# A change to a kernel

A Trainium2 kernel in raw Bass. Each change is traced through the code before it is run; then its result is given, and at the end why.

## The kernel

This version passes the check below. Parts that the changes do not touch are left out, as marked.

~~~python
from contextlib import ExitStack
import concourse.bass as bass
from concourse import mybir
ALU = mybir.AluOpType
ACT = mybir.ActivationFunctionType
F32 = mybir.dt.float32
BF16 = mybir.dt.bfloat16
I32 = mybir.dt.int32
AX = mybir.AxisListType.X
DVE = (mybir.EngineType.DVE,)
PE = (mybir.EngineType.PE,)
SP = (mybir.EngineType.SP,)
P = 128
U = 5
# ... lines 15 to 17 left out
def gps_layer(nc, x, src, dst, edge_weight, gnn_W, gnn_b, Wq, Wk, Wv, Wm, W1, W2, g1, b1, g2, b2,
              gate_w, gate_b, ew1, ew2, ew3, out):
    N, C = x.shape
    KC = C // P
    NT = -(-N // P)
    LAST = N - (NT - 1) * P
    TURNS = NT // U
    E = src.shape[0]
    NG = 10
    GE = -(-E // (P * NG))
    COLS = GE * NG
    ALL_COLS = GE * (NG + 2)
    FULL = E // COLS
    REST = E - FULL * COLS
    GT = GE
    BINS = NT
    CROSS = BINS - 1
    FIELDS = 3
# ... lines 36 to 45 left out
    NE = gate_w.shape[1]
    EH = ew1.shape[2]
    EHC = EH // P
    ETILES = (2 * N + NE * (P - 1)) // P
    HD = C // HEADS
    HPC = P // HD
    WS = 4
    assert NT == U * TURNS and NG % 2 == 0 and FULL < P and ETILES % WS == 0
# ... lines 54 to 60 stand in the diff
        def sem(name):
            return ctx.enter_context(nc.semaphore(name))
        xnT = sb("xnT", [P, KC, NT * P])
        agg = sb("agg", [P, NT, C])
        arena = sb("arena", [P, 2 * GT * C])
        rows = [arena[:, h * GT * C:(h + 1) * GT * C].rearrange("p (t c) -> p t c", c=C) for h in range(2)]
        xn = arena[:, 0:NT * C].rearrange("p (t c) -> p t c", c=C)
        ident = sb("ident", [P, P])
        iota = sb("iota", [P, P])
        before = sb("before", [P, P])
        after = sb("after", [P, P])
# ... lines 72 to 84 left out
        g2r = sb("g2r", [P, C])
        gate_row = sb("gate_row", [P, NE])
        KV = sb("KV", [P, KC, P + 1])
        KVd = sb("KVd", [P, KC, P + HPC])
# ... lines 89 to 95 stand in the diff
        tiny = sb("tiny", [P, 8, 32])
        epsc = sb("epsc", [P, 1])
        start_space = logits[:, :, :].rearrange("p t e -> p (t e)")
        x_stat = start_space[:, 0:8 * NT].rearrange("p (t s) -> p t s", s=8)
        x_root = start_space[:, 8 * NT:10 * NT].rearrange("p (a t) -> p a t", a=2)
        stat = sb("stat", [P, 3, U, 10])
        edge_i = sb("edge_i", [P, 2, ALL_COLS], I32)
        edge = sb("edge", [P, FIELDS, ALL_COLS])
# ... lines 104 to 127 left out
        def ring(width, slots_=U, start=None):
            if start is not None:
                at[0] = start
            a = arena[:, at[0]:at[0] + slots_ * width].rearrange("p (s c) -> p s c", c=width)
            at[0] += slots_ * width
            return a
        y_ring = ring(C, 2 * U, GT * C)
        k_neg = ring(C)
        keys_of = ring(C)
        assert at[0] <= 2 * GT * C
        tok = ring(C, U, 0)
        feat = ring(C)
        neg = ring(C)
        wide = ring(2 * C)
        n3 = ring(C)
        n3T = ring(C, 2)
        assert at[0] <= 2 * GT * C
# ... lines 145 to 151 stand in the diff
        e_w1, e_w2, e_w3 = ([a[:, b:b + n] for a in e_slots]
                            for b, n in ((0, KC * EH), (KC * EH, KC * EH), (2 * KC * EH, EHC * C)))
        e_end = at[0] + (WS - 1) * slot_size
        e_x = e_space[:, slot_size:slot_size + WS * C].rearrange("p (s c) -> p s c", c=C)
        assert e_end + NT * P <= 2 * GT * C
# ... lines 157 to 167 stand in the diff
            for s in shape:
                n *= s
            a = arena[:, r_at[0]:r_at[0] + n]
            r_at[0] += n
# ... lines 172 to 175 left out
        bank = [psum[:, i * 512:(i + 1) * 512] for i in range(8)]
# ... lines 177 to 179 left out
        edges_padded, edges_loaded, weights_loaded, first_weights, zero_pad = sem("edges_padded"), sem("edges_loaded"), sem("weights_loaded"), sem("first_weights"), sem("zero_pad")
        consts_ready, var_ready, std_ready, xn_ready, y_stored = sem("consts_ready"), sem("var_ready"), sem("std_ready"), sem("xn_ready"), [sem(f"y_stored{h}") for h in range(2)]
        x_loaded = [sem(f"x_loaded{i}") for i in range(TURNS)]
        gnn_turned, gnnT_ready = sem("gnn_turned"), sem("gnnT_ready")
        xn_turned, xnT_kept, ky_made, y_kept, k_exp, k_ready = sem("xn_turned"), sem("xnT_kept"), sem("ky_made"), sem("y_kept"), sem("k_exp"), sem("k_ready")
        xk_added, xk_ready, kv_made, kvd_ready = sem("xk_added"), sem("xk_ready"), sem("kv_made"), sem("kvd_ready")
        base_ready, biases_loaded = sem("base_ready"), sem("biases_loaded")
        counts_ready, prefix_ready, record_ready, reordered, list_ready = sem("counts_ready"), sem("prefix_ready"), sem("record_ready"), sem("reordered"), sem("list_ready")
        hot_ready, met, evicted, scaled, cross_ready = sem("hot_ready"), sem("met"), sem("evicted"), sem("scaled"), sem("cross_ready")
        gathered = [[sem(f"gathered{h}_{q}") for q in range(ROW_BATCHES)] for h in range(2)]
        places_ready, slot_hot_ready = sem("places_ready"), sem("slot_hot_ready")
        ring_q, ring_qneg, ring_qexp, ring_qelu = sem("ring_q"), sem("ring_qneg"), sem("ring_qexp"), sem("ring_qelu")
        ring_att, ring_msg, ring_msgT, ring_msgT_sb = sem("ring_att"), sem("ring_msg"), sem("ring_msgT"), sem("ring_msgT_sb")
        ring_mm, ring_n1, ring_n1T, ring_n1T_sb = sem("ring_mm"), sem("ring_n1"), sem("ring_n1T"), sem("ring_n1T_sb")
        ring_h, ring_h_sb, ring_h2, ring_h2_read = sem("ring_h"), sem("ring_h_sb"), sem("ring_h2"), sem("ring_h2_read")
        ring_x1 = sem("ring_x1")
        ring_n3, n3_stored, ring_n3T, ring_n3T_sb, ring_gate, logits_made = sem("ring_n3"), sem("n3_stored"), sem("ring_n3T"), sem("ring_n3T_sb"), sem("ring_gate"), sem("logits_made")
        ring_var = [sem(f"ring_var{n}") for n in range(3)]
        ring_std = [sem(f"ring_std{n}") for n in range(3)]
        logits_neg, exp_ready, choice_counts, choice_prefix, slots_ready = sem("logits_neg"), sem("exp_ready"), sem("choice_counts"), sem("choice_prefix"), sem("slots_ready")
        etiles_made, row_numbers, tile_numbers = sem("etiles_made"), sem("row_numbers"), sem("tile_numbers")
        places_made, tokens_summed, tokens_ready = sem("places_made"), sem("tokens_summed"), sem("tokens_ready")
        e_weights = [sem(f"e_weights{s}") for s in range(WS)]
# ... lines 203 to 210 stand in the diff
            return t + 1
        def tile_of(a, i, j):
            return a[:].rearrange("p (a b) c -> p a b c", b=U)[:, bass.ds(i, 1), j, :].rearrange("p a c -> p (a c)")
        def xnT_of(k, i, j):
            return xnT[:, k, :].rearrange("p (a b c) -> p a b c", b=U, c=P)[:, bass.ds(i, 1), j, :].rearrange("p a c -> p (a c)")
        def edges_of(a, g):
            return a.rearrange("p (g c) -> p g c", c=GE)[:, bass.ds(g, 1), :].rearrange("p g c -> p (g c)")
# ... lines 218 to 224 left out
        def _(sp):
            sp.sem_inc(n3_stored, 16)
            def load_x(i):
                if i < TURNS - 1:
                    sp.dma_start(agg[:, i * U:(i + 1) * U, :], x_tiles[:, i * U:(i + 1) * U, :]).then_inc(x_loaded[i], 16)
                else:
                    sp.dma_start(agg[:, NT - U:NT - 1, :], x_tiles[:, NT - U:NT - 1, :]).then_inc(x_loaded[i], 16)
                    sp.wait_ge(zero_pad, 1)
                    sp.dma_start(agg[0:LAST, NT - 1, :], x[(NT - 1) * P:N, :]).then_inc(x_loaded[i], 16)
            load_x(0)
            sp.wait_ge(edges_padded, 1)
            for a, b in ((edge_i[:, 0, :], src), (edge_i[:, 1, :], dst), (edge[:, 2, :], edge_weight)):
                sp.dma_start(a[0:FULL, 0:COLS], b[0:FULL * COLS].rearrange("(p c) -> p c", c=COLS)).then_inc(edges_loaded, 16)
                sp.dma_start(a[FULL:FULL + 1, 0:REST], b[FULL * COLS:E].rearrange("(p c) -> p c", p=1)).then_inc(edges_loaded, 16)
            for i in range(1, TURNS):
                load_x(i)
            chunks = "(k p) n -> p k n"
            for a, b in ((gnn_raw[:, :, :], gnn_W), (wky[:, :, 0:C], Wk), (wv[:, :, :], Wv)):
                sp.dma_start(a, b.rearrange(chunks, p=P)).then_inc(first_weights, 16)
            for a, b in ((bias_row[:, 0, :], b2), (bias_row[:, 1, :], gnn_b)):
                sp.dma_start(a, b.rearrange("(a c) -> a c", a=1).to_broadcast([P, C])).then_inc(biases_loaded, 16)
            loads = [(wq[:, :, :], Wq.rearrange(chunks, p=P)), (wm[:, :, :], Wm.rearrange(chunks, p=P)),
                     (w1[:, :, :], W1.rearrange(chunks, p=P)),
                     (w2[:, :, :], W2.rearrange(chunks, p=P)), (gw[:, :, :], gate_w.rearrange(chunks, p=P)),
                     (g2r[:, :], g2.rearrange("(a c) -> a c", a=1).to_broadcast([P, C])),
                     (gate_row[:, :], gate_b.rearrange("(a c) -> a c", a=1).to_broadcast([P, NE]))]
            for a, b in loads:
                sp.dma_start(a, b).then_inc(weights_loaded, 16)
            with nc.allow_non_contiguous_dma(reason="two short columns"):
                for k in range(KC):
                    sp.dma_start(g1c[:, k:k + 1], g1[k * P:(k + 1) * P].rearrange("(p a) -> p a", a=1)).then_inc(weights_loaded, 16)
                    sp.dma_start(b1c[:, k:k + 1], b1[k * P:(k + 1) * P].rearrange("(p a) -> p a", a=1)).then_inc(weights_loaded, 16)
            y_tiles = y_rows[0:(NT - 1) * P, :].rearrange("(t p) c -> p t c", p=P)
            for i in range(TURNS):
                sp.wait_ge(y_kept, (i + 1) * U)
                half = (i % 2) * U
                if i < TURNS - 1:
                    sp.dma_start(y_tiles[:, i * U:(i + 1) * U, :], y_ring[:, half:half + U, :]).then_inc(y_stored[i % 2], 16)
                else:
# ... lines 264 to 282 stand in the diff
                return nc.values_load(owner[0:1, :].rearrange("p (a b) -> p a b", b=WS)[:, bass.ds(q, 1), s], engines=SP,
                                   min_val=0, max_val=NE - 1,
                                   skip_runtime_bounds_check_because="it is a minimum with NE - 1 of a count")
            def e_load_weights(e, s, kinds):
                for w, b, k in kinds:
                    sp.dma_start(w[s].rearrange("p (k n) -> p k n", k=k),
                                 b.rearrange("e (k p) n -> e p k n", p=P)[bass.ds(e, 1), :, :, :].rearrange("e p k n -> (e p) k n"))\
                        .then_inc(e_weights[s], 16)
            up, down = ((e_w1, ew1, KC), (e_w2, ew2, KC)), ((e_w3, ew3, EHC),)
            sp.wait_ge(slots_ready, 1)
            sp.wait_ge(n3_stored, 16 + 16 * TURNS + 16)
# ... lines 294 to 300 stand in the diff
                    n = q * WS + s
                    e = e_owner(q, s)
                    sp.wait_ge(e_h2, n - WS + 3)
                    sp.nop(nofuse=True)
                    e_load_weights(e, s, up)
# ... lines 306 to 319 stand in the diff
                act.sem_inc(s, U)
            act.sem_inc(e_silu, 2)
            act.wait_ge(consts_ready, 1)
            def x_roots(i):
# ... lines 324 to 326 left out
            def slot_hot(g, k):
# ... lines 328 to 330 left out
                if k >= 2 or not isinstance(g, int) or g >= 1:
                    act.wait_ge(reordered, g * CHUNKS + k - 1)
                    act.nop(nofuse=True)
                for c in range(CH):
                    act.activation(in_slot[k % 2][:, c, :], iota[:, :], ACT.Abs, bias=place_f[:, k * CH + c:k * CH + c + 1])
# ... lines 336 to 343 left out
            def cross_nodes(g, h):
                act.wait_ge(list_ready, g + 1)
                act.nop(nofuse=True)
                _, col_of = nc.values_load_multi_w_load_instructions(
                    cross_col[h][0:1, :], engines=(mybir.EngineType.Activation,), min_val=0, max_val=GT,
                    skip_runtime_bounds_check_because="tiles are clipped when the list is made")
                for b in range(CROSS):
                    last = act.activation(cross_node[h][:, b:b + 1], node[h][:, bass.ds(col_of[b], 1)], ACT.Copy)
# ... lines 352 to 417 left out
            act.wait_ge(evicted, RING + NG * UNITS)
            def q_exp(i, j):
                act.wait_ge(ring_qneg, ready(i * U + j))
                act.nop(nofuse=True)
                act.activation(neg[:, j, :], neg[:, j, :], ACT.Exp).then_inc(ring_qexp, 1)
            def copy_out(i, j, produced, b, to, done):
                act.wait_ge(produced, ready(i * U + j))
                act.nop(nofuse=True)
                act.activation(to, bank[b][:, 0:C], ACT.Copy).then_inc(done, 1)
            def n3_turned(i, j):
                copy_out(i, j, ring_n3T, 5 + j % 2, n3T[:, j % 2, :], ring_n3T_sb)
            def std(n, i, j):
                act.wait_ge(ring_var[n], ready(i * U + j))
                act.nop(nofuse=True)
                act.activation(stat[:, n, j, 8:9], stat[:, n, j, 7:8], ACT.Sqrt, bias=epsc[:, 0:1]).then_inc(ring_std[n], 1)
            def n1_turned(i, j):
                act.wait_ge(ring_n1T, ready(i * U + j))
# ... lines 435 to 439 left out
            def hidden(i, j):
                act.wait_ge(ring_h, ready(i * U + j))
# ... lines 442 to 468 left out
            for j in range(U + 1):
                if j < U:
                    std(2, TURNS - 1, j)
                if j >= 1:
                    n3_turned(TURNS - 1, j - 1)
            act.wait_ge(logits_neg, 1)
            act.activation(logits[:, :, :], logits[:, :, :], ACT.Exp).then_inc(exp_ready, 1)
            for c in range(2):
                act.wait_ge(etiles_made, c + 1)
                act.activation(numbered[:, c, :, 0, :], in_etile[:, c, :, :], ACT.Copy, scale=token[:, 0, 0:1]).then_inc(row_numbers, 1)
            act.preload_act_table(ACT.Silu)
            with act.Fori(0, ETILES // 2) as i:
                for h in range(2):
                    n = 2 * i + h
                    act.wait_ge(e_h1, n + 3)
                    act.wait_ge(e_hidden, n + 1)
# ... lines 485 to 487 left out
        def _(pool):
            pool.memset(edge_i[:, :, :], 0)
            pool.memset(edge[:, 2, :], 0.0)
            pool.drain().then_inc(edges_padded, 1)
            pool.memset(agg[:, NT - 1, :], 0.0)
# ... lines 493 to 504 left out
            pool.affine_select(out=ident[:, :], in_=ident[:, :], compare_op=ALU.not_equal, fill=1.0, base=0,
                               pattern=[[-1, P]], channel_multiplier=1)
            pool.affine_select(out=before[:, :], in_=before[:, :], compare_op=ALU.is_gt, fill=0.0, base=0,
                               pattern=[[1, P]], channel_multiplier=-1)
            pool.affine_select(out=after[:, :], in_=after[:, :], compare_op=ALU.is_gt, fill=0.0, base=0,
                               pattern=[[-1, P]], channel_multiplier=1)
            pool.affine_select(out=valid[:, NT - 1:NT], in_=valid[:, NT - 1:NT], compare_op=ALU.is_gt, fill=0.0, base=LAST,
                               pattern=[[0, 1]], channel_multiplier=-1)
            pool.iota(iota[:, :], [[1, P]], base=0, channel_multiplier=0, allow_small_or_imprecise_dtypes=True)
            pool.iota(tile_start[:, :], [[P, GT]], base=0, channel_multiplier=0, allow_small_or_imprecise_dtypes=True)
# ... lines 515 to 522 stand in the diff
                own = slice(i * U, (i + 1) * U)
                pool.wait_ge(xn_ready, i + 1)
                pool.tensor_tensor(agg[:, own, :], agg[:, own, :], xn[:, own, :], ALU.add)
                pool.drain()
                pool.tensor_tensor(agg[:, own, :], agg[:, own, :], bias_row[:, 0, :].unsqueeze(1).to_broadcast([P, U, C]), ALU.add)
            pool.drain().then_inc(base_ready, 1)
            def gather(g, h):
                pool.wait_ge(list_ready, g + 1)
                pool.nop(nofuse=True)
                for t in range(GT):
                    pool.indirect_dma_start(rows[h][:, t, :], None, y_rows,
                                            bass.IndirectOffsetOnAxis(ap=gather_i[h][:, t:t + 1], axis=0)).then_inc(gathered[h][t // HB], 16)
            pool.wait_ge(xk_added, NT)
            pool.wait_ge(y_stored[0], 64)
            pool.wait_ge(y_stored[1], 32)
            gather(0, 0)
            gather(1, 1)
            with pool.Fori(0, NG // 2 - 1) as i:
                for h in range(2):
                    gather(2 * i + h + 2, h)
# ... lines 543 to 569 stand in the diff
                pe.sem_inc(s, U)
            for s in (e_turned, e_h1, e_h2, e_out):
                pe.sem_inc(s, 2)
            def turn(j, a, b=None):
                for k in range(KC):
                    last = pe.transpose(bank[j if b is None else b][:, k * P:(k + 1) * P], a[:, j, k * P:(k + 1) * P], ident[:, :])
# ... lines 576 to 582 left out
            def prefix(g):
                pe.wait_ge(counts_ready, g + 1)
                pe.nop(nofuse=True)
                if not isinstance(g, int) or g >= 1:
                    pe.wait_ge(list_ready, g)
# ... lines 588 to 619 left out
            def sum_xk(i):
                for j in range(U):
                    t = i * U + j
                    pe.wait_ge(k_ready, t + 1)
                    tokens = P if t < NT - 1 else LAST
# ... lines 625 to 687 left out
            pe.wait_ge(evicted, RING + NG * UNITS)
# ... lines 689 to 697 left out
            def attend(i, j):
                pe.wait_ge(ring_qelu, ready(i * U + j))
# ... lines 700 to 704 left out
            def turn_msg(i, j):
                pe.wait_ge(ring_msg, ready(i * U + j))
                pe.nop(nofuse=True)
                turn(j, tok).then_inc(ring_msgT, 1)
            def merge(i, j):
                pe.wait_ge(ring_msgT_sb, ready(i * U + j))
                pe.nop(nofuse=True)
                project(j, wm, C).then_inc(ring_mm, 1)
            def turn_n1(i, j):
                pe.wait_ge(ring_n1, ready(i * U + j))
                pe.nop(nofuse=True)
                turn(j, tok).then_inc(ring_n1T, 1)
            def hidden(i, j):
                pe.wait_ge(ring_n1T_sb, ready(i * U + j))
# ... lines 719 to 725 left out
            def hidden_down(i, j):
                pe.wait_ge(ring_h_sb, ready(i * U + j))
# ... lines 728 to 732 left out
            def turn_n3(i, j):
                pe.wait_ge(ring_n3, ready(i * U + j))
                pe.nop(nofuse=True)
                turn(j, n3, 5 + j % 2).then_inc(ring_n3T, 1)
            def gate(i, j):
                pe.wait_ge(ring_n3T_sb, ready(i * U + j))
# ... lines 739 to 744 left out
            def dense(i, past):
                for j in range(U):
                    query(i, j)
                if past is not None:
# ... lines 749 to 757 left out
                for j in range(U):
# ... lines 759 to 761 left out
                    if past is not None:
# ... lines 763 to 768 left out
            with pe.Fori(1, TURNS) as i:
                dense(i, i - 1)
            for step, j in ((turn_n3, 0), (turn_n3, 1), (gate, 0), (turn_n3, 2), (gate, 1), (turn_n3, 3), (gate, 2),
                            (turn_n3, 4), (gate, 3), (gate, 4)):
                step(TURNS - 1, j)
# ... lines 774 to 776 left out
            for c in range(2):
                for s in (places_made, row_numbers, tile_numbers):
                    pe.wait_ge(s, c + 1)
                for t in range(NT):
                    tokens = P if t < NT - 1 else LAST
                    last = pe.matmul(bank[6][:, 0:2 * ETILES], in_place[0:tokens, c, t, :],
# ... lines 783 to 796 stand in the diff
                pe.wait_ge(e_feat, n + 1)
                pe.nop(nofuse=True)
                for k in range(KC):
                    last = pe.transpose(bank[4 + h][:, k * P:(k + 1) * P], e_x[:, s, k * P:(k + 1) * P], ident[:, :])
                last.then_inc(e_turned, 1)
            def e_up(n, q, s):
                h = s % 2
                pe.wait_ge(e_feat, n + 3)
                pe.wait_ge(e_weights[s], 48 * q + 48)
                pe.wait_ge(e_hidden, n + 1)
                pe.nop(nofuse=True)
                for b, w, done in ((h, e_w1, e_h1), (2 + h, e_w2, e_h2)):
                    for m in range(EHC):
                        for k in range(KC):
                            last = pe.matmul(bank[b][:, m * P:(m + 1) * P], w[s][:, k * EH + m * P:k * EH + (m + 1) * P],
                                             e_xT[:, h, k * P:(k + 1) * P], start=(k == 0), stop=(k == KC - 1))
                    last.then_inc(done, 1)
# ... lines 814 to 820 stand in the diff
                                     start=(k == 0), stop=(k == EHC - 1))
                last.then_inc(e_out, 1)
            e_turn(0, 0, 0)
            e_up(0, 0, 0)
            e_turn(1, 0, 1)
            with pe.Fori(0, ETILES // WS - 1) as q:
                for s in range(WS):
                    e_up(q * WS + s + 1, q + (s + 1) // WS, (s + 1) % WS)
                    e_turn(q * WS + s + 2, q + (s + 2) // WS, (s + 2) % WS)
                    e_down(q * WS + s, s)
            q = ETILES // WS - 1
            for s in range(WS):
                if s + 1 < WS:
                    e_up(q * WS + s + 1, q, s + 1)
                if s + 2 < WS:
                    e_turn(q * WS + s + 2, q, s + 2)
                e_down(q * WS + s, s)
        @block.vector
        def _(dve):
            for s in (ring_qneg, ring_qelu, ring_msg, ring_n1, ring_h2_read, ring_x1, ring_n3, *ring_var):
# ... lines 841 to 848 stand in the diff
                    dve.bn_stats(x_stat[:, t, 0:6], agg[:, t, :])
                dve.drain()
                for t in range(i * U, (i + 1) * U):
                    last = dve.bn_aggr(x_stat[:, t, 6:8], x_stat[:, t, 0:6])
                last.then_inc(var_ready, 1)
            def x_norm(i):
# ... lines 855 to 858 left out
                for t in range(i * U, (i + 1) * U):
                    last = dve.tensor_scalar(xn[:, t, :], agg[:, t, :], x_stat[:, t, 6:7], x_root[:, 1, t:t + 1],
                                             ALU.subtract, ALU.mult)
                last.then_inc(xn_ready, 1)
            def count_bins(g):
                dve.tensor_tensor(in_bin[:, :, :], edges_of(bin_f, g).unsqueeze(1).to_broadcast([P, BINS, GE]),
                                  iota[:, 0:BINS].unsqueeze(2).to_broadcast([P, BINS, GE]), ALU.is_equal)
                dve.drain()
                flat = in_bin[:, :, :].rearrange("p b c -> p (b c)")
                dve.tensor_tensor_scan(count[:, 1:1 + BINS * GE], flat, flat, 0.0, ALU.add, ALU.max).then_inc(counts_ready, 1)
            def find_places(g):
# ... lines 870 to 872 left out
                dve.scalar_tensor_tensor(places, cross_before.unsqueeze(2).to_broadcast([P, BINS, GE]), -1.0, places,
                                         ALU.add, ALU.add)
                dve.tensor_copy(ends[:, :], ends_col)
                dve.drain()
                dve.tensor_tensor(places, places, in_bin[:, :, :], ALU.mult)
                dve.tensor_scalar(meets[:, :], tile_start[:, :], ends[:, 0:1], None, ALU.is_ge)
                dve.drain()
                with nc.allow_low_precision(reason="each sum is one whole number and zeros"):
                    dve.tensor_reduce(place_i[:, 0, :], places.rearrange("p b c -> p c b"), AX, ALU.add)
# ... lines 882 to 885 left out
                dve.tensor_scalar(place_f[:, :], place_i[:, 2, :], -1.0, None, ALU.mult).then_inc(places_ready, 1)
            def make_records(g, k):
# ... lines 888 to 896 left out
                dve.tensor_tensor(record[k % 2][:, :, :, :], in_tile[:, :, :].unsqueeze(2).to_broadcast([P, CH, FIELDS, GT]),
                                  fields.unsqueeze(3).to_broadcast([P, CH, FIELDS, GT]), ALU.mult).then_inc(record_ready, 1)
            def make_list(g, h):
# ... lines 900 to 917 left out
                dve.drain().then_inc(list_ready, 1)
            def keys(i):
                for j in range(U):
# ... lines 921 to 924 left out
                    dve.scalar_tensor_tensor(keys_of[:, j, :], bank[j][:, 0:C], 0.0, k_neg[:, j, :], ALU.max, ALU.add).then_inc(k_ready, 1)
# ... lines 926 to 975 left out
            def add_up(g, h):
                for b in range(BATCHES):
# ... lines 978 to 991 left out
                    for unit in range(b * HB // 2, (b + 1) * HB // 2):
# ... lines 993 to 1000 left out
                        else:
                            first = 2 * unit - GT + 1
# ... lines 1003 to 1029 left out
            def queries(i):
                for j in range(U + 2):
                    if j < U:
                        dve.wait_ge(ring_q, ready(i * U + j))
                        dve.nop(nofuse=True)
                        dve.tensor_scalar(neg[:, j, :], bank[j][:, 0:C], 0.0, None, ALU.min).then_inc(ring_qneg, 1)
                    if j >= 2:
                        t = j - 2
                        dve.wait_ge(ring_qexp, ready(i * U + t))
                        dve.nop(nofuse=True)
                        dve.scalar_tensor_tensor(wide[:, t, 0:C], bank[t][:, 0:C], 0.0, neg[:, t, :], ALU.max, ALU.add).then_inc(ring_qelu, 1)
            def messages(i):
                for j in range(U + 2):
# ... lines 1043 to 1056 left out
                    if j < U:
                        dve.wait_ge(ring_att, ready(i * U + j))
# ... lines 1059 to 1063 left out
            def layer_norm(n, i, produced, source, result):
                for j in range(U + 2):
                    if j < U:
                        if produced is not None:
                            dve.wait_ge(produced, ready(i * U + j))
                            dve.nop(nofuse=True)
                        dve.bn_stats(stat[:, n, j, 0:6], source(j))
                    if 1 <= j < U + 1:
                        dve.wait_ge(ring_std[n], ready(i * U + j - 1))
# ... lines 1073 to 1080 left out
            def plain(n, source, to, done, wait=None):
                def result(j):
                    t = j - 1
                    if 0 <= t < U:
                        if wait is not None:
                            wait(t)
                        dve.tensor_scalar(to[:, t, :], source(t), stat[:, n, t, 6:7], stat[:, n, t, 9:10], ALU.subtract, ALU.mult)\
                            .then_inc(done, 1)
                return result
            def residual(i):
                def result(j):
# ... lines 1092 to 1095 left out
                    if j >= 2:
                        t = j - 2
                        dve.scalar_tensor_tensor(tile_of(agg, i, t), tok[:, t, :], stat[:, 1, t, 9:10], tile_of(agg, i, t), ALU.mult, ALU.add)\
                            .then_inc(ring_x1, 1)
                return result
            def last_norm_and_gate(i):
# ... lines 1102 to 1109 left out
                dve.tensor_tensor(logits[:, :, :].rearrange("p (a b) e -> p a b e", b=U)[:, bass.ds(i, 1), :, :]
                                  .rearrange("p a b e -> p (a b) e"),
                                  bank[7][:, 0:U * NE].rearrange("p (b e) -> p b e", b=U),
                                  gate_row[:, :].unsqueeze(1).to_broadcast([P, U, NE]), ALU.add).then_inc(logits_made, 1)
# ... lines 1114 to 1122 left out
            with dve.Fori(1, TURNS) as i:
                dense(i, i - 1)
            dve.drain()
            last_norm_and_gate(TURNS - 1)
# ... lines 1127 to 1130 left out
            pick, first, total = routing(NT), routing(NT), routing(NT)
            iota_e = iota[:, 0:NE].unsqueeze(1).to_broadcast([P, NT, NE])
            def wide_of(a):
                return a.unsqueeze(2).to_broadcast([P, NT, NE])
            dve.tensor_reduce(top, logits[:, :, :], AX, ALU.max)
            dve.drain()
            dve.tensor_tensor(logits[:, :, :], logits[:, :, :], wide_of(top), ALU.subtract).then_inc(logits_neg, 1)
            dve.wait_ge(exp_ready, 1)
            dve.tensor_reduce(total, logits[:, :, :], AX, ALU.add)
# ... lines 1140 to 1142 left out
            dve.tensor_tensor(logits[:, :, :], logits[:, :, :], wide_of(total), ALU.mult)
            dve.drain()
            for c, chosen in ((0, hot1), (1, hot2)):
                dve.tensor_reduce(gates[:, c, :], logits[:, :, :], AX, ALU.max)
                dve.drain()
                dve.tensor_tensor(cand, logits[:, :, :], wide_of(gates[:, c, :]), ALU.not_equal)
                dve.drain()
                dve.scalar_tensor_tensor(cand, cand, float(NE), iota_e, ALU.mult, ALU.add)
# ... lines 1151 to 1155 left out
                if c == 0:
                    dve.scalar_tensor_tensor(logits[:, :, :], hot1, -2.0, logits[:, :, :], ALU.mult, ALU.add)
                    dve.drain()
            dve.tensor_tensor(total, gates[:, 0, :], gates[:, 1, :], ALU.add)
            dve.drain()
            dve.reciprocal(total, total)
# ... lines 1162 to 1175 stand in the diff
            dve.tensor_tensor(cand, hot1, hot2, ALU.add)
            dve.drain()
            dve.tensor_tensor(taken, cand.rearrange(by_expert), valid[:, :].unsqueeze(1).to_broadcast([P, NE, NT]), ALU.mult)
# ... lines 1179 to 1181 left out
            dve.tensor_tensor_scan(run[:, 1:1 + NE * NT], flat, flat, 0.0, ALU.add, ALU.max)
# ... lines 1183 to 1185 left out
            dve.tensor_tensor(tiny[:, 0, 0:NE], end, begin, ALU.subtract).then_inc(choice_counts, 1)
            dve.wait_ge(choice_prefix, 1)
            tiles_i = routing(NE, dt=I32)
            dve.tensor_scalar(tiles_i, bank[7][:, 32:32 + NE], float(P - 1), None, ALU.add)
# ... lines 1190 to 1194 left out
            dve.tensor_tensor_scan(tiny[:, 2, 0:NE], tiny[:, 1, 0:NE], tiny[:, 1, 0:NE], 0.0, ALU.add, ALU.max)
            dve.drain()
            dve.tensor_tensor(tiny[:, 3, 0:NE], tiny[:, 2, 0:NE], tiny[:, 1, 0:NE], ALU.subtract)
            dve.drain()
            dve.scalar_tensor_tensor(tiny[:, 3, 0:NE], tiny[:, 3, 0:NE], float(P), begin, ALU.mult, ALU.subtract)
            dve.drain()
            dve.tensor_tensor(tiny[:, 3, 0:NE], bank[7][:, 0:NE], tiny[:, 3, 0:NE], ALU.add)
            dve.drain()
            spot = run[:, 0:NE * NT].rearrange("p (e t) -> p e t", t=NT)
            dve.tensor_tensor(spot, spot, tiny[:, 3, 0:NE].unsqueeze(2).to_broadcast([P, NE, NT]), ALU.add)
            dve.drain()
            for c, chosen in ((0, hot1), (1, hot2)):
                dve.tensor_tensor(taken, spot, chosen.rearrange(by_expert), ALU.mult)
                dve.drain()
                dve.tensor_reduce(first, taken.rearrange("p e t -> p t e"), AX, ALU.add)
                dve.drain()
                dve.tensor_copy(slots[:, c, :], first)
                dve.drain()
            over = routing(ETILES, NE)
            dve.tensor_tensor(over[0:1], tiny[0:1, 2, 0:NE].unsqueeze(1).to_broadcast([1, ETILES, NE]),
                              iota[0:1, 0:ETILES].unsqueeze(2).to_broadcast([1, ETILES, NE]), ALU.is_le)
            dve.drain()
            last_of = routing(ETILES)
            dve.tensor_reduce(last_of[0:1], over[0:1], AX, ALU.add)
            dve.drain()
            dve.tensor_scalar(last_of[0:1], last_of[0:1], float(NE - 1), None, ALU.min)
# ... lines 1221 to 1223 left out
            dve.tensor_scalar(slot_parts[:, 0, :, :], slots[:, :, :], P - 1, None, ALU.bitwise_and)
            dve.tensor_scalar(slot_parts[:, 1, :, :], slots[:, :, :], 7, None, ALU.arith_shift_right)
            dve.drain()
            for part, to, n, done in ((1, in_etile, ETILES, etiles_made), (0, in_place, P, places_made)):
# ... lines 1228 to 1258 stand in the diff
                dve.nop(nofuse=True)
                dve.tensor_copy(e_xT[:, h, :], bank[4 + h][:, 0:C]).then_inc(e_feat, 1)
            def e_gated(n, h):
                dve.wait_ge(e_silu, n + 3)
                dve.wait_ge(e_h2, n + 3)
# ... lines 1264 to 1292 stand in the diff
_OUTS = [((3125, 256), 'float32')]
def kernel(**inputs):
    import numpy as _np
# ... lines 1296 to 1300 left out
    for name in _INS:
        a = _np.ascontiguousarray(inputs[name])
        arrays[f"in_{name}_dram"] = a
        args.append(nc.dram_tensor(f"in_{name}_dram", a.shape, _mybir.dt.from_np(a.dtype), kind="ExternalInput").ap())
    for i, (shape, dtype) in enumerate(_OUTS):
        dt = _mybir.dt.from_np(_np.dtype(dtype))
        args.append(nc.dram_tensor(f"out_{i}_dram", shape, dt, kind="ExternalOutput").ap())
# ... lines 1308 to 1310 left out
~~~

## The check

Each version is built for the chip and then run in the instruction-level simulator with its race detector on. The run must end, and the outputs must be finite and agree with the reference within bounds. A version can fail by a data race, a semaphore race, a deadlock, NaN or inf, wrong values, a read of memory that it has not written, or a refusal by the build. The simulator fills memory that was never written with NaN and refuses most reads of bytes that still belong to an earlier tile.

## Change 1, to the kernel above

~~~diff
--- before.py
+++ after.py
@@ -54,7 +54,7 @@
     assert GE % CH == 0 and GT % HB == 0 and CROSS % HB == 0 and HB % 2 == 0 and 2 * UNITS % RING == 0
     y_rows = nc.dram_tensor("y_rows", [N, C], F32).ap()
     n3_rows = nc.dram_tensor("n3_rows", [N, C], F32).ap()
-    sum_rows = nc.dram_tensor("sum_rows", [N + P, C], F32).ap()
+    chosen_rows = nc.dram_tensor("chosen_rows", [2 * NT * P + P, C], F32).ap()
     with ExitStack() as ctx:
         def sb(name, shape, dt=F32):
             return ctx.enter_context(nc.sbuf_tensor(name, shape, dt))
@@ -89,7 +89,7 @@
         logits = sb("logits", [P, NT, NE])
         slots = sb("slots", [P, 2, NT], I32)
         slot_parts = sb("slot_parts", [P, 2, 2, NT], I32)
-        token = sb("token", [P, NT, 2])
+        token = sb("token", [P, NT, 3])
         spare_row = sb("spare_row", [P, 1])
         gates = sb("gates", [P, 2, NT])
         owner = sb("owner", [1, ETILES], I32)
@@ -145,7 +145,7 @@
         e_xT = ring(C, 2, 0)
         e_act = ring(EH, 2)
         e_hid = ring(EH, 2)
-        e_y = ring(C, 2)
+        e_y = ring(C, WS)
         e_space = xnT[:, :, :].rearrange("p k n -> p (k n)")
         slot_size = 2 * KC * EH + EHC * C
         e_slots = [arena[:, at[0] + s * slot_size:at[0] + (s + 1) * slot_size] for s in range(WS - 1)] + [e_space[:, 0:slot_size]]
@@ -157,11 +157,10 @@
         in_place = arena[:, e_end:e_end + NT * P].bitcast(BF16).rearrange("p (a t s) -> p a t s", a=2, s=P)
         in_etile = e_space[:, 0:NT * ETILES].bitcast(BF16).rearrange("p (a t n) -> p a t n", a=2, n=ETILES)
         numbered = e_space[:, NT * ETILES:3 * NT * ETILES].bitcast(BF16).rearrange("p (a t b n) -> p a t b n", a=2, b=2, n=ETILES)
-        token_tile, unused, slot_gate = (edge[:, 0, n * ETILES:(n + 1) * ETILES] for n in range(3))
+        token_tile, unused, second = (edge[:, 0, n * ETILES:(n + 1) * ETILES] for n in range(3))
         token_of, back_at = (edge[:, 1, n * ETILES:(n + 1) * ETILES].bitcast(I32) for n in range(2))
-        gate_rest = edge[:, 2, 0:2 * NT].rearrange("p (a t) -> p a t", a=2)
-        gate_piece = edge[:, 2, 2 * NT:5 * NT].bitcast(BF16).rearrange("p (a n t) -> p a n t", a=2, n=3)
-        gated = agg[:, :, :].rearrange("p t c -> p (t c)")[:, 0:3 * NT * ETILES].bitcast(BF16).rearrange("p (a t b n) -> p a t b n", a=2, b=3, n=ETILES)
+        back0, back1 = ([arena[:, (2 * i + c) * U * C:(2 * i + c + 1) * U * C].rearrange("p (t c) -> p t c", c=C) for i in range(TURNS)]
+                        for c in range(2))
         r_at = [0]
         def routing(*shape, dt=F32):
             n = 1
@@ -203,8 +202,8 @@
         e_rows = [sem(f"e_rows{s}") for s in range(WS)]
         e_turned, e_feat, e_h1, e_h2, e_silu, e_hidden, e_out, e_out_sb = (
             sem("e_turned"), sem("e_feat"), sem("e_h1"), sem("e_h2"), sem("e_silu"), sem("e_hidden"), sem("e_out"), sem("e_out_sb"))
-        e_added = sem("e_added")
-        x1_stored, gates_made, gates_summed, gates_ready, out_written = sem("x1_stored"), sem("gates_made"), sem("gates_summed"), sem("gates_ready"), sem("out_written")
+        e_saved = [sem(f"e_saved{s}") for s in range(WS)]
+        chosen_back, out_ready, out_written = [sem(f"chosen_back{i}") for i in range(TURNS)], sem("out_ready"), sem("out_written")
         def ready(t):
             return t + 1 + U
         def free(t):
@@ -264,19 +263,13 @@
                     sp.dma_start(y_tiles[:, i * U:NT - 1, :], y_ring[:, half:half + U - 1, :]).then_inc(y_stored[i % 2], 16)
                     sp.dma_start(y_rows[(NT - 1) * P:N, :], y_ring[0:LAST, half + U - 1, :]).then_inc(y_stored[i % 2], 16)
             def store_n3(i):
-                sp.wait_ge(ring_x1, ready(i * U + U - 1))
-                if i < TURNS - 1:
-                    sp.dma_start(sum_tiles[:, i * U:(i + 1) * U, :], agg[:, i * U:(i + 1) * U, :]).then_inc(x1_stored, 16)
-                else:
-                    sp.dma_start(sum_tiles[:, i * U:NT - 1, :], agg[:, i * U:NT - 1, :]).then_inc(x1_stored, 16)
-                    sp.dma_start(sum_rows[(NT - 1) * P:N, :], agg[0:LAST, NT - 1, :]).then_inc(x1_stored, 16)
                 sp.wait_ge(ring_n3, ready(i * U + U - 1))
                 if i < TURNS - 1:
                     sp.dma_start(n3_tiles[:, i * U:(i + 1) * U, :], n3[:, :, :]).then_inc(n3_stored, 16)
                 else:
                     sp.dma_start(n3_tiles[:, i * U:NT - 1, :], n3[:, 0:U - 1, :]).then_inc(n3_stored, 16)
                     sp.dma_start(n3_rows[(NT - 1) * P:N, :], n3[0:LAST, U - 1, :]).then_inc(n3_stored, 16)
-            n3_tiles, sum_tiles = (a[0:(NT - 1) * P, :].rearrange("(t p) c -> p t c", p=P) for a in (n3_rows, sum_rows))
+            n3_tiles = n3_rows[0:(NT - 1) * P, :].rearrange("(t p) c -> p t c", p=P)
             for i in range(TURNS):
                 store_n3(i)
             def e_owner(q, s):
@@ -294,7 +287,6 @@
             for s in range(WS):
                 if s == WS - 1:
                     sp.wait_ge(tokens_ready, 1)
-                    sp.wait_ge(gates_made, 6)
                 e_load_weights(e_owner(0, s), s, up + down)
             with sp.Fori(1, ETILES // WS) as q:
                 for s in range(WS):
@@ -306,14 +298,21 @@
                     sp.wait_ge(e_out, n - WS + 3)
                     sp.nop(nofuse=True)
                     e_load_weights(e, s, down)
-            body = (NT - 1) * P
-            rest = "n c -> (n c)"
-            sp.wait_ge(e_added, 16 * ETILES)
-            sp.dma_start(out[0:body, :].rearrange("(p t) c -> p (t c)", p=P),
-                         sum_rows[0:body, :].rearrange("(p t) c -> p (t c)", p=P)).then_inc(out_written, 16)
-            sp.dma_start(out[body:N, :].rearrange(rest).rearrange("(a b) -> a b", a=16),
-                         sum_rows[body:N, :].rearrange(rest).rearrange("(a b) -> a b", a=16)).then_inc(out_written, 16)
-            sp.wait_ge(out_written, 32)
+            for s in range(WS):
+                sp.wait_ge(e_saved[s], 16 * (ETILES // WS))
+            for i in range(TURNS):
+                for c, to in ((0, back0[i]), (1, back1[i])):
+                    first = (c * NT + i * U) * P
+                    sp.dma_start(to, chosen_rows[first:first + U * P, :].rearrange("(t p) c -> p t c", p=P)).then_inc(chosen_back[i], 16)
+            out_tiles = out[0:(NT - 1) * P, :].rearrange("(t p) c -> p t c", p=P)
+            for i in range(TURNS):
+                sp.wait_ge(out_ready, i + 1)
+                if i < TURNS - 1:
+                    sp.dma_start(out_tiles[:, i * U:(i + 1) * U, :], agg[:, i * U:(i + 1) * U, :]).then_inc(out_written, 16)
+                else:
+                    sp.dma_start(out_tiles[:, i * U:NT - 1, :], agg[:, i * U:NT - 1, :]).then_inc(out_written, 16)
+                    sp.dma_start(out[(NT - 1) * P:N, :], agg[0:LAST, NT - 1, :]).then_inc(out_written, 16)
+            sp.wait_ge(out_written, 16 * (TURNS + 1))
         @block.scalar
         def _(act):
             for s in (ring_qexp, ring_msgT_sb, ring_n1T_sb, ring_h_sb, ring_n3T_sb, *ring_std):
@@ -515,8 +514,9 @@
             pool.drain().then_inc(consts_ready, 1)
             pool.iota(cross_bin[:, :], [[P, CROSS]], base=P, channel_multiplier=0, allow_small_or_imprecise_dtypes=True)
             pool.iota(token[:, :, 0], [[0, NT]], base=0, channel_multiplier=1, allow_small_or_imprecise_dtypes=True)
-            pool.iota(token[:, :, 1], [[1, NT]], base=1, channel_multiplier=0, allow_small_or_imprecise_dtypes=True)
-            pool.iota(spare_row[:, :], [[0, 1]], base=N + P, channel_multiplier=1, allow_small_or_imprecise_dtypes=True)
+            for c in range(2):
+                pool.iota(token[:, :, 1 + c], [[1, NT]], base=1 + c * NT, channel_multiplier=0, allow_small_or_imprecise_dtypes=True)
+            pool.iota(spare_row[:, :], [[0, 1]], base=2 * NT * P + P, channel_multiplier=1, allow_small_or_imprecise_dtypes=True)
             pool.wait_ge(biases_loaded, 32)
             pool.tensor_tensor(bias_row[:, 0, :], bias_row[:, 0, :], bias_row[:, 1, :], ALU.add)
             for i in range(TURNS):
@@ -543,27 +543,23 @@
             for c in range(2):
                 pool.wait_ge(etiles_made, c + 1)
                 pool.tensor_tensor(numbered[:, c, :, 1, :], in_etile[:, c, :, :],
-                                   token[:, :, 1].unsqueeze(2).to_broadcast([P, NT, ETILES]), ALU.mult).then_inc(tile_numbers, 1)
+                                   token[:, :, 1 + c].unsqueeze(2).to_broadcast([P, NT, ETILES]), ALU.mult).then_inc(tile_numbers, 1)
             def e_gather(n):
                 pool.indirect_dma_start(e_x[:, n % WS, :], None, n3_rows, bass.IndirectOffsetOnAxis(ap=token_of[:, n:n + 1], axis=0))\
                     .then_inc(e_rows[n % WS], 16)
-            def e_add(n):
-                pool.wait_ge(e_out_sb, n + 3)
-                if n >= 1:
-                    pool.wait_ge(e_added, 16 * n)
-                pool.indirect_dma_start(sum_rows, bass.IndirectOffsetOnAxis(ap=back_at[:, n:n + 1], axis=0), e_y[:, n % 2, :], None,
-                                        compute_op=ALU.add).then_inc(e_added, 16)
+            def e_save(n):
+                pool.wait_ge(e_out_sb, n + WS + 1)
+                pool.indirect_dma_start(chosen_rows, bass.IndirectOffsetOnAxis(ap=back_at[:, n:n + 1], axis=0), e_y[:, n % WS, :], None)\
+                    .then_inc(e_saved[n % WS], 16)
             pool.wait_ge(tokens_ready, 1)
             pool.wait_ge(n3_stored, 16 + 16 * TURNS + 16)
             for n in range(WS):
                 e_gather(n)
-            pool.wait_ge(x1_stored, 16 * TURNS + 16)
-            pool.wait_ge(gates_ready, 1)
             for n in range(ETILES):
                 if n + WS < ETILES:
                     pool.wait_ge(e_turned, n + 3)
                     e_gather(n + WS)
-                e_add(n)
+                e_save(n)
         @block.tensor
         def _(pe):
             for s in (ring_q, ring_att, ring_msgT, ring_mm, ring_n1T, ring_h, ring_h2, ring_n3T):
@@ -783,14 +779,6 @@
                                      numbered[0:tokens, c, t, :, :].rearrange("p b n -> p (b n)"),
                                      start=(c == 0 and t == 0), stop=(c == 1 and t == NT - 1))
             last.then_inc(tokens_summed, 1)
-            for c in range(2):
-                pe.wait_ge(gates_made, 3 * c + 3)
-                for t in range(NT):
-                    tokens = P if t < NT - 1 else LAST
-                    last = pe.matmul(bank[7][:, 64:64 + 3 * ETILES], in_place[0:tokens, c, t, :],
-                                     gated[0:tokens, c, t, :, :].rearrange("p b n -> p (b n)"),
-                                     start=(c == 0 and t == 0), stop=(c == 1 and t == NT - 1))
-            last.then_inc(gates_summed, 1)
             def e_turn(n, q, s):
                 h = s % 2
                 pe.wait_ge(e_rows[s], 16 * q + 16)
@@ -814,7 +802,7 @@
             def e_down(n, s):
                 h = s % 2
                 pe.wait_ge(e_hidden, n + 3)
-                pe.wait_ge(e_out_sb, n + 1)
+                pe.wait_ge(e_out_sb, n + WS - 1)
                 pe.nop(nofuse=True)
                 for k in range(EHC):
                     last = pe.matmul(bank[6 + h][:, 0:C], e_hid[:, h, k * P:(k + 1) * P], e_w3[s][:, k * C:(k + 1) * C],
@@ -841,8 +829,9 @@
                 dve.sem_inc(s, U)
             dve.sem_inc(logits_made, 1)
             dve.sem_inc(evicted, RING)
-            for s in (e_feat, e_hidden, e_out_sb):
+            for s in (e_feat, e_hidden):
                 dve.sem_inc(s, 2)
+            dve.sem_inc(e_out_sb, WS)
             def x_stats(i):
                 dve.wait_ge(x_loaded[i], 16 if i < TURNS - 1 else 32)
                 for t in range(i * U, (i + 1) * U):
@@ -1162,14 +1151,6 @@
             dve.drain()
             for c in range(2):
                 dve.tensor_tensor(gates[:, c, :], gates[:, c, :], total, ALU.mult)
-            dve.drain()
-            dve.tensor_copy(gate_rest[:, :, :], gates[:, :, :])
-            for n in range(3):
-                dve.drain()
-                dve.tensor_copy(gate_piece[:, :, n, :], gate_rest[:, :, :])
-                if n < 2:
-                    dve.drain()
-                    dve.tensor_tensor(gate_rest[:, :, :], gate_rest[:, :, :], gate_piece[:, :, n, :], ALU.subtract)
             taken = routing(NE, NT)
             run = routing(1 + NE * NT)
             by_expert = "p t e -> p e t"
@@ -1228,31 +1209,20 @@
                 for c in range(2):
                     dve.tensor_tensor(to[:, c, :, :], slot_parts[:, part, c, :].unsqueeze(2).to_broadcast([P, NT, n]),
                                       iota[:, 0:n].unsqueeze(1).to_broadcast([P, NT, n]), ALU.is_equal).then_inc(done, 1)
-            def gated_slots(c):
-                for n in range(3):
-                    dve.tensor_tensor(gated[:, c, :, n, :], in_etile[:, c, :, :],
-                                      gate_piece[:, c, n, :].unsqueeze(2).to_broadcast([P, NT, ETILES]), ALU.mult).then_inc(gates_made, 1)
-            dve.wait_ge(x1_stored, 16 * TURNS + 16)
-            dve.drain()
-            gated_slots(0)
             dve.wait_ge(tokens_summed, 1)
             dve.tensor_scalar(token_tile[:, :], bank[6][:, ETILES:2 * ETILES], -1.0, None, ALU.add)
             dve.drain()
             dve.scalar_tensor_tensor(token_tile[:, :], token_tile[:, :], float(P), bank[6][:, 0:ETILES], ALU.mult, ALU.add)
             dve.drain()
-            dve.tensor_scalar(token_of[:, :], token_tile[:, :], 0.0, None, ALU.max)
+            dve.tensor_scalar(second[:, :], token_tile[:, :], float(NT * P), -float(NT * P), ALU.is_ge, ALU.mult)
+            dve.drain()
+            dve.tensor_tensor(second[:, :], second[:, :], token_tile[:, :], ALU.add)
+            dve.drain()
+            dve.tensor_scalar(token_of[:, :], second[:, :], 0.0, None, ALU.max)
+            dve.tensor_scalar(unused[:, :], token_tile[:, :], 0.0, None, ALU.is_lt)
+            dve.drain()
+            dve.scalar_tensor_tensor(back_at[:, :], unused[:, :], spare_row[:, 0:1], token_tile[:, :], ALU.mult, ALU.add)
             dve.drain().then_inc(tokens_ready, 1)
-            gated_slots(1)
-            dve.tensor_scalar(unused[:, :], token_tile[:, :], 0.0, None, ALU.is_lt)
-            dve.drain()
-            dve.scalar_tensor_tensor(back_at[:, :], unused[:, :], spare_row[:, 0:1], token_tile[:, :], ALU.mult, ALU.add)
-            dve.wait_ge(gates_summed, 1)
-            summed = bank[7][:, 64:64 + 3 * ETILES].rearrange("p (b n) -> p b n", b=3)
-            dve.tensor_copy(slot_gate[:, :], summed[:, 2, :])
-            for n in (1, 0):
-                dve.drain()
-                dve.tensor_tensor(slot_gate[:, :], summed[:, n, :], slot_gate[:, :], ALU.add)
-            dve.drain().then_inc(gates_ready, 1)
             def e_feature(n, h):
                 dve.wait_ge(e_turned, n + 3)
                 dve.wait_ge(e_h2, n + 1)
@@ -1264,29 +1234,41 @@
                 dve.wait_ge(e_out, n + 1)
                 dve.nop(nofuse=True)
                 dve.tensor_tensor(e_hid[:, h, :], bank[2 + h][:, :], e_act[:, h, :], ALU.mult).then_inc(e_hidden, 1)
-            def e_result(n, n_half, h):
+            def e_result(n, q, s):
                 dve.wait_ge(e_out, n + 3)
-                if n_half is not None:
-                    dve.wait_ge(e_added, 32 * n_half + 16 * h - 16)
+                if q is not None:
+                    dve.wait_ge(e_saved[s], 16 * q)
                 dve.nop(nofuse=True)
-                gate_of = (slot_gate[:, n:n + 1] if isinstance(n, int) else
-                           slot_gate[:, :].rearrange("p (a b) -> p a b", b=2)[:, bass.ds(n_half, 1), h])
-                dve.tensor_scalar(e_y[:, h, :], bank[6 + h][:, 0:C], gate_of, None, ALU.mult).then_inc(e_out_sb, 1)
+                dve.tensor_copy(e_y[:, s, :], bank[6 + s % 2][:, 0:C]).then_inc(e_out_sb, 1)
+            def four(q):
+                for s in range(WS):
+                    n = q * WS + s
+                    e_gated(n + 1, (s + 1) % 2)
+                    e_feature(n + 2, s % 2)
+                    e_result(n, None if isinstance(q, int) and q == 0 else q, s)
             e_feature(0, 0)
             e_gated(0, 0)
             e_feature(1, 1)
-            for h in range(2):
-                e_gated(h + 1, 1 - h)
-                e_feature(h + 2, h)
-                e_result(h, None, h)
-            with dve.Fori(1, ETILES // 2 - 1) as i:
-                for h in range(2):
-                    e_gated(2 * i + h + 1, 1 - h)
-                    e_feature(2 * i + h + 2, h)
-                    e_result(2 * i + h, i, h)
-            e_gated(ETILES - 1, 1)
-            e_result(ETILES - 2, ETILES // 2 - 1, 0)
-            e_result(ETILES - 1, ETILES // 2 - 1, 1)
+            four(0)
+            with dve.Fori(1, ETILES // WS - 1) as q:
+                four(q)
+            last = ETILES // WS - 1
+            for s in range(WS):
+                n = last * WS + s
+                if s + 1 < WS:
+                    e_gated(n + 1, (s + 1) % 2)
+                if s + 2 < WS:
+                    e_feature(n + 2, s % 2)
+                e_result(n, last, s)
+            for i in range(TURNS):
+                dve.wait_ge(chosen_back[i], 32)
+                for c, a in ((0, back0[i]), (1, back1[i])):
+                    for j in range(U):
+                        t = i * U + j
+                        done = dve.scalar_tensor_tensor(agg[:, t, :], a[:, j, :], gates[:, c, t:t + 1], agg[:, t, :], ALU.mult, ALU.add)
+                    if c == 0:
+                        dve.drain()
+                done.then_inc(out_ready, 1)
 _INS = ['x', 'src', 'dst', 'edge_weight', 'L0_gnn_W', 'L0_gnn_b', 'L0_mix_Wq', 'L0_mix_Wk', 'L0_mix_Wv', 'L0_mix_Wm',
         'L0_mix_W1', 'L0_mix_W2', 'L0_mix_g1', 'L0_mix_b1', 'L0_mix_g2', 'L0_mix_b2', 'L0_ffn_gate_w', 'L0_ffn_gate_b',
         'L0_ffn_w1', 'L0_ffn_w2', 'L0_ffn_w3']
~~~

### Trace

1. Hunks in order.
 - DRAM `sum_rows` becomes `chosen_rows` with `2*NT*P+P` rows.
 - `token` gets a third column.
 - `e_y` grows from 2 to WS slots.
 - `slot_gate`, `gate_rest`, `gate_piece` and `gated` go. `second` takes the third part of `edge[:, 0]`, and `back0`/`back1` are laid on the arena.
 - `e_added`, `x1_stored`, `gates_made`, `gates_summed` and `gates_ready` go. `e_saved[4]`, `chosen_back[5]` and `out_ready` come.
 - SP: the x1 store and one wait go. The tail reads `chosen_rows` back and stores `out` from `agg`.
 - Pool: new iotas, a multiplier per choice, and `e_save` for `e_add`.
 - PE: the gate sum on bank 7 goes, and the `e_down` wait changes.
 - DVE: the `e_out_sb` seed becomes WS, the gate splitting goes, new index arithmetic comes, `e_result` copies, and a final combine is added.

2. Sizes. N=3125 and C=256 come from `_OUTS`, so KC=2, NT=25, LAST=3125-3072=53, TURNS=5. `bank[2 + h][:, :]` multiplied into `e_hid` gives EH=512 and EHC=4, so slot_size is 2048+1024=3072 columns. E and NE are not printed.

3. Does the arena still fit? `e_xT` 512, `e_act` 1024, `e_hid` 1024 and `e_y` 1024 give 3584. Three slots bring `e_end` to 12800, and `in_place` ends at 16000. It was 15488. The assert needs 2*GT*256 >= 16000, so GT >= 32 where the old form needed 31. GT=GE follows E. Only GE=31 would break it, and `GE % CH == 0`, `GT % HB == 0` and even HB exclude the odd 31. The assert holds.

4. `back0` and `back1` take ten pieces of 1280 columns, 0 to 12800, inside the arena and over `e_xT`, `e_act`, `e_hid`, `e_y` and weight slots 0 to 2. Could a reader still be active there? SP first runs `sp.wait_ge(e_saved[s], 16 * (ETILES // WS))` for every s. Save n follows `e_out_sb`, which follows `e_out` of n, so all PE reads of weights and `e_hid`, all DVE reads of `e_act`, and the reads of `e_y` by the saves are finished. The full increment means landed data, as the Trainium skill's DMA page states.

5. `e_out_sb` is seeded with 4. `e_down(n)` writes bank 6+h and needs result n-2: 4+(n-1)=n+3, which is `n + WS - 1`. For n=0 and 1 the waits are 3 and 4, met by the seed; for n=2 the wait is 5, met by result 0. `e_save(n)` needs 4+n+1=n+5, which is `n + WS + 1`. Both are exact.

6. `e_y[:, s]` reuse: `dve.wait_ge(e_saved[s], 16 * q)`. At q=0 it is skipped, and at q=1 it asks 16, one save. The next save on s waits for this result, so one DMA at a time uses each of these semaphores. The last q asks 16*(ETILES//WS-1), which matches.

7. Can the reordered loops deadlock? DVE in `four` runs `e_gated(n+1)`, `e_feature(n+2)`, `e_result(n)`; PE runs `e_up(n+1)`, `e_turn(n+2)`, `e_down(n)`. `e_turn(n+2)` needs gather n+2, issued at Pool step n-2 or in the opening four. Pool step n needs turn n, then result n. At n=4, `e_result(4)` asks for save 0, which Pool issued at step 0. The tail stops at the same last indices as PE. No cycle forms.

8. Removed waits. SP's slot 3 overlays `in_etile` in `e_space`, and `gates_made` guarded the DVE readers of it. Those readers are gone. The remaining readers feed `numbered`, PE consumes that, and `tokens_summed` precedes `tokens_ready`. The `x1_stored` wait protected `agg` from `gated`; nothing overwrites `agg` now until the final combine. The gate matmul on bank 7 also leaves with all of its waits.

9. Index values. Choice c, tile t gives 1+t+25c, at most 50, exact in bf16, and the row part is at most 127. `token_tile` is 128*(tile-1)+row. For choice 1, `is_ge` 3200 times -3200 brings it back to a token number for `token_of`, maximum 3124, inside `n3_rows`. An empty slot has -128. `second` leaves it and max gives 0. `back_at` there is 6528+p-128=6400+p, up to 6527, and the tensor has 6528 rows. Each dependent pair has a `drain`, and the last drain raises `tokens_ready` after `back_at`, so `e_save` is covered by Pool's wait on it.

10. Do saves collide? Real rows are distinct across all tiles, since each choice of each token has one slot. Spare rows 6400+p are hit by the empty slots of several experts' last tiles, and saves n to n+3 may be in flight together. The old `e_added` chain is gone. The Trainium skill's DMA page says that nothing orders such DMAs, so these writes are unordered on the chip. Rows from 6400 up are never read: the read-back ends at row 6400. The values are dead, yet a detector comparing dynamic rows could object. Within one DMA the spare rows differ by p, so the uniqueness rule holds.

11. Who writes every row the read-back touches? For i=4, c=0 it reads rows 2560 to 3199, and c=1 reads 5760 to 6399. PE sums only `in_place[0:tokens, ...]`, with 53 tokens in the last tile, so rows 3125 to 3199 and 6325 to 6399 receive no save. These 75 rows per choice are read unwritten, into partitions 53 to 127 of tile 4 of the last piece.

12. Where do those bytes go? The combine computes `agg[:, t, :]` over 128 partitions, so in tile 24 partitions 53 to 127 may become NaN. VectorE lanes are independent per partition, so nothing crosses. The only store of that tile is `sp.dma_start(out[(NT - 1) * P:N, :], agg[0:LAST, NT - 1, :])`, 53 partitions. The output stays finite. Whether a refusal comes at the load depends on how the simulator treats unwritten DRAM in a DMA. The version before had accumulating DMAs into `sum_rows` spare rows which no printed line had written, and it ran; that suggests unwritten DRAM is not refused as such, though no compute engine read the result there.

13. Combine: `chosen_back[i]` at 32 is both loads. The c=0 pass, `drain`, then the c=1 pass order the read after write on `agg`. `gates` was finished long before. Per token the sum is x1+g0*y0+g1*y1 in fp32, the mathematics required. `out_written`: four full stores plus two give 96=16*6.

14. Weighing: semaphores, slots, space and index values close. Two risks stay: the unwritten pad rows passing through SBUF (certain access, value kept out of the output) and the unordered spare-row writes (dead data). The riskiest access is the read-back of rows 3125 to 3199, kept out of the result by the `agg[0:LAST, ...]` store. A pass is forecast by a modest margin.

Verdict before the run: it passes the check (chance of passing: 57 in 100).

### Result

The version failed with a data race.

~~~text
RaceCondition: Single-core race (core 0)
WRITE(chosen_rows) without proper synchronization with prior op WRITE(chosen_rows) that updates e_saved1 to 32, but this WRITE only waited on e_saved1 >= 16. Both are SDMA packets (numbered per (queue, engine) ring, over the whole run, in the order their producers registered them): prior is packet #435 on SWDGE queue 0 (qPoolDynamic) engine 1; current is packet #439 on SWDGE queue 0 (qPoolDynamic) engine 1: same ring (engine 1), but no packet from #435 up to (not including) #439 carries DMB or WB, and a bit on the later packet itself orders nothing before it. Remedy: DMB or WB on the earlier p [cut]
Prior Instruction I-2815 :  PL DMACopy out=[dt.float32@chosen_rows_set:[[256, 6528], [1, 256]]] in=[dt.float32@arena_set+2816:[[21504, 128], [1, 256]], dt.int32@edge_set+573:[[1512, 128], [1, 1]], R[Pool_last_index_2813]] queue=qPoolDynamic mode=Copy oob_is_err=True cce_op=AluOpType.bypass single_packet=False ant_dge_precooked=False  update:S[e_saved1]+=16
Current Instruction I-2831 :  PL DMACopy out=[dt.float32@chosen_rows_set:[[256, 6528], [1, 256]]] in=[dt.float32@arena_set+3328:[[21504, 128], [1, 256]], dt.int32@edge_set+575:[[1512, 128], [1, 1]], R[Pool_last_index_2829]] queue=qPoolDynamic mode=Copy oob_is_err=True cce_op=AluOpType.bypass single_packet=False ant_dge_precooked=False  update:S[e_saved3]+=16
~~~

## Trying a fix

Step 10 found it: `e_saved1` to 32 is save 5, `e_saved3` save 7 (arena+2816, +3328). Empty slots share rows 6400+p; wait 16 covers save 1 only. The message is cut. Each tile needs its own spare rows; step 11's unwritten rows leave the read-back too.

~~~diff
--- before.py
+++ after.py
@@ -55,5 +55,5 @@
     y_rows = nc.dram_tensor("y_rows", [N, C], F32).ap()
     n3_rows = nc.dram_tensor("n3_rows", [N, C], F32).ap()
-    chosen_rows = nc.dram_tensor("chosen_rows", [2 * NT * P + P, C], F32).ap()
+    chosen_rows = nc.dram_tensor("chosen_rows", [2 * NT * P + ETILES * P, C], F32).ap()
     with ExitStack() as ctx:
         def sb(name, shape, dt=F32):
@@ -304,5 +304,8 @@
                 for c, to in ((0, back0[i]), (1, back1[i])):
                     first = (c * NT + i * U) * P
-                    sp.dma_start(to, chosen_rows[first:first + U * P, :].rearrange("(t p) c -> p t c", p=P)).then_inc(chosen_back[i], 16)
+                    full = U if i < TURNS - 1 else U - 1
+                    sp.dma_start(to[:, 0:full, :], chosen_rows[first:first + full * P, :].rearrange("(t p) c -> p t c", p=P)).then_inc(chosen_back[i], 16)
+                    if full < U:
+                        sp.dma_start(to[0:LAST, full, :], chosen_rows[first + full * P:first + full * P + LAST, :]).then_inc(chosen_back[i], 16)
             out_tiles = out[0:(NT - 1) * P, :].rearrange("(t p) c -> p t c", p=P)
             for i in range(TURNS):
@@ -1222,5 +1225,9 @@
             dve.tensor_scalar(unused[:, :], token_tile[:, :], 0.0, None, ALU.is_lt)
             dve.drain()
-            dve.scalar_tensor_tensor(back_at[:, :], unused[:, :], spare_row[:, 0:1], token_tile[:, :], ALU.mult, ALU.add)
+            dve.scalar_tensor_tensor(second[:, :], iota[:, 0:ETILES], float(P), unused[:, :], ALU.mult, ALU.mult)
+            dve.drain()
+            dve.tensor_tensor(second[:, :], second[:, :], token_tile[:, :], ALU.add)
+            dve.drain()
+            dve.scalar_tensor_tensor(back_at[:, :], unused[:, :], spare_row[:, 0:1], second[:, :], ALU.mult, ALU.add)
             dve.drain().then_inc(tokens_ready, 1)
             def e_feature(n, h):
@@ -1262,5 +1269,5 @@
                 e_result(n, last, s)
             for i in range(TURNS):
-                dve.wait_ge(chosen_back[i], 32)
+                dve.wait_ge(chosen_back[i], 32 if i < TURNS - 1 else 64)
                 for c, a in ((0, back0[i]), (1, back1[i])):
                     for j in range(U):
~~~

Empty slots of tile n now go to row 6400+128n+p, inside the enlarged tensor and exact in fp32, so no two saves share a row. `second` is rewritten only after a drain. The last piece loads 53 rows per choice, with four DMAs counted as 64; its other partitions keep finite weights from slot 2 and are never stored. No SBUF is added. An unseen fault in the final combine remains the main risk. Chance of passing: 84 in 100.

The patched version passed the check.

The pass confirms that separate spare rows per tile cure the race; no order between saves was added, so their overlap stays. "Each tile needs its own spare rows" is stricter than the code asks: `e_result` waits for the save four before it, so only saves fewer than four apart need distinct spare rows. In the last piece each choice loads four whole tiles and then 53 rows of tile 24, which is 565 rows and not 53. It was not run on a chip. The split read-back was not tested alone, so the pass does not show that it was needed. The patch costs a larger `chosen_rows`, two more vector instructions with drains and two more loads in the last piece.

## Why change 1 failed

The check lists a data race among the failures and makes no exception for bytes that nobody reads. Before the change, `pool.wait_ge(e_added, 16 * n)` ordered each write to a spare row after the one before. The Trainium skill's DMA page says that writes like those of `e_save` are unordered on a chip too, but these bytes are dead there.

The trace in hindsight. Step 10 reached the cause, wrote "a detector comparing dynamic rows could object" and left that open. Step 14 then demoted it to "dead data" and named the read-back as the riskiest access. Its words "semaphores, slots, space and index values close" were false of the semaphores, since none orders a save after the two before it. The assumption was that values nobody reads excuse unordered writes. The removed `pool.wait_ge(e_added, 16 * n)`, set against `e_save`, which waits only on `e_out_sb`, showed the loss of order before the run.

Step 12 inferred from the earlier accumulating DMAs that unwritten DRAM is not refused; that is weak evidence. The message of the failing run names only two saves, and the patched version does not load the 75 pad rows per choice, so neither run settles the point.

The recounts of steps 3, 5, 6 and 9 hold.

To carry over. When a chain of serialised scatters is replaced by overlapping ones, check that no two scatters that can be in flight together write the same row, dump rows for unused entries included, or keep a wait between those that do, because the race check also counts writes to rows nobody reads.
